# A change to a kernel

A Trainium2 kernel in Tile. Each change is traced through the code before it is run; then its result is given, and at the end why.

## The inputs

From the reference program:

~~~python
kernel_name = 'mk_prb_d2_jaxref_r4_b881b1'
~~~

The reference program's inputs, by name, type and shape:

~~~text
L0_attn_x: float32 [2, 2048, 256]
L0_attn_W_in: float32 [768, 256]
L0_attn_W_out: float32 [256, 256]
L0_attn_W_g1: float32 [128, 256]
L0_attn_W_g2: float32 [256, 128]
L0_attn_ln_w: float32 [256]
L0_ffn_weight: float32 [256, 256]
L0_ffn_bias: float32 [256]
L1_attn_Wq: float32 [256, 256]
L1_attn_bq: float32 [256]
L1_attn_Wk: float32 [256, 256]
L1_attn_bk: float32 [256]
L1_attn_Wv: float32 [256, 256]
L1_attn_bv: float32 [256]
L1_attn_Wf: float32 [256, 256]
L1_attn_bf: float32 [256]
L1_ffn_gate_W: float32 [8, 256]
L1_ffn_W_gate: float32 [8, 1024, 256]
L1_ffn_W_up: float32 [8, 1024, 256]
L1_ffn_W_down: float32 [8, 256, 1024]
~~~

## The kernel

This version passes the check below. Parts that the changes do not touch are left out, as marked.

~~~python
from contextlib import ExitStack
import numpy as np
import concourse.bass as bass
import concourse.tile as tile
from concourse import bass_isa, mybir
from concourse._compat import with_exitstack
F32 = mybir.dt.float32
BF16 = mybir.dt.bfloat16
I32 = mybir.dt.int32
AF = mybir.ActivationFunctionType
ALU = mybir.AluOpType
AX = mybir.AxisListType
PSUM = bass.MemoryType.PSUM
P = 128
B, N, E = 2, 2048, 256
NT = B * N // P
TPB = N // P
ST = 512
NSTRIP = B * N // ST
HG = 2
LEVELS = 7
LN_EPS = 1e-5
H1, HD, HR = 16, 16, 32
NG = H1 // 4
CENTER = N // 2
NEG_INF = -1.0e9
NE, FF = 8, 1024
NFC = FF // P
SINKHORN_ITERS = 20
def layernorm(nc, pool, dst, src, eps, expo):
    n = src.shape[1]
    st = pool.tile([P, n, 6], F32, tag="ln_st", name="ln_st")
    mv = pool.tile([P, n, 2], F32, tag="ln_mv", name="ln_mv")
    for c in range(n):
        nc.vector.bn_stats(st[:, c, :], src[:, c, :])
    for c in range(n):
        nc.vector.bn_aggr(mv[:, c, :], st[:, c, :])
    ve = pool.tile([P, n], F32, tag="ln_ve", name="ln_ve")
    nc.vector.tensor_scalar(ve, mv[:, :, 1], eps, None, ALU.add)
    rstd = pool.tile([P, n], F32, tag="ln_rstd", name="ln_rstd")
    nc.gpsimd.tensor_tensor(rstd, ve, expo[:, :n], ALU.pow)
    for c in range(n):
        nc.vector.tensor_scalar(
            dst[:, c, :], src[:, c, :], mv[:, c, 0:1], rstd[:, c : c + 1], ALU.subtract, ALU.mult
        )
def mx_dequantised(nc, pool, src):
    n = src.shape[1] * E
    nb = n // 32
    def blocks(t):
        return t.rearrange("p (b k) -> p b k", k=32)
    def work(name, dt=F32):
        return pool.tile([P, n], dt, tag=f"mx_{name}", name=f"mx_{name}")
    x = src.rearrange("p c e -> p (c e)")
    amax = pool.tile([P, nb], F32, tag="mx_amax", name="mx_amax")
    nc.vector.tensor_reduce(amax, blocks(x), AX.X, ALU.max, apply_absolute_value=True)
    scale = pool.tile([P, nb], F32, tag="mx_scale", name="mx_scale")
    nc.vector.tensor_scalar(scale, amax, 1.0 / 7.5, 1e-30, ALU.mult, ALU.max)
    rscale = pool.tile([P, nb], F32, tag="mx_rscale", name="mx_rscale")
    nc.vector.reciprocal(rscale, scale)
    nscale = pool.tile([P, nb], F32, tag="mx_nscale", name="mx_nscale")
# ... lines 61 to 70 left out
    r = work("r")
    nc.vector.scalar_tensor_tensor(r, pw, 1.5 * 2.0**20, v, ALU.mult, ALU.add)
    nr = work("nr")
    nc.vector.scalar_tensor_tensor(nr, pw, 1.5 * 2.0**20, r, ALU.mult, ALU.subtract)
    nc.gpsimd.tensor_tensor(r, nr, v, ALU.add)
    nc.vector.scalar_tensor_tensor(r, r, -16.0, pw, ALU.mult, ALU.is_ge)
    nc.gpsimd.tensor_tensor(r, r, pw, ALU.mult)
    nc.vector.scalar_tensor_tensor(nr, r, 0.125, nr, ALU.mult, ALU.add)
    nc.gpsimd.tensor_tensor(
        blocks(v), blocks(nr), nscale.unsqueeze(2).to_broadcast([P, nb, 32]), ALU.mult
    )
    return v.rearrange("p (c e) -> p c e", e=E)
@with_exitstack
def two_layers(ctx: ExitStack, tc: tile.TileContext, a: dict, out: bass.AP):
    nc = tc.nc
    x_in = a["x"].rearrange("b n e -> (b n) e").rearrange("(t p) e -> p t e", p=P)
    out_v = out.rearrange("b n e -> (b n) e").rearrange("(t p) e -> p t e", p=P)
    const = ctx.enter_context(tc.tile_pool(name="const", bufs=1))
    keep = ctx.enter_context(tc.tile_pool(name="keep", bufs=1))
    def load(name, shape, view=None, eng=None, dt=F32):
        t = const.tile(shape, dt, tag=name, name=name)
        (eng or nc.sync).dma_start(out=t, in_=view if view is not None else a[name])
        return t
    ident = load("ident", [P, P])
    expo = const.tile([P, 4], F32, tag="expo", name="expo")
    nc.vector.memset(expo, -0.5)
    ones_row = const.tile([1, P], F32, tag="ones_row", name="ones_row")
    nc.vector.memset(ones_row, 1.0)
    ones_mat = const.tile([P, P], F32, tag="ones_mat", name="ones_mat")
    nc.vector.memset(ones_mat, 1.0)
    gwT = load("gwT", [P, 2, NE], a["gwT"].rearrange("(c p) e -> p c e", p=P), nc.scalar)
    acc = keep.tile([P, NT, E], F32, tag="acc", name="acc")
    xn2T = keep.tile([P, 2, B * N], F32, tag="xn2T", name="xn2T")
    la = keep.tile([P, NT, NE], F32, tag="la", name="la")
    layer0(tc, a, x_in, acc, xn2T, la, ident, expo, ones_row, gwT)
    weights = layer1_attention(tc, a, acc, xn2T, la, keep, ident, ones_row, ones_mat)
    layer1_experts(tc, a, out_v, acc, xn2T, weights)
@with_exitstack
def layer0(ctx, tc, a, x_in, acc, xn2T, la, ident, expo, ones_row, gwT):
    nc = tc.nc
    w = ctx.enter_context(tc.tile_pool(name="l0w", bufs=1))
    p1 = ctx.enter_context(tc.tile_pool(name="l0p1", bufs=1))
    p2 = ctx.enter_context(tc.tile_pool(name="l0p2", bufs=2))
    ps_a = ctx.enter_context(tc.tile_pool(name="l0ps_a", bufs=2, space=PSUM))
    ps_m = ctx.enter_context(tc.tile_pool(name="l0ps_m", bufs=2, space=PSUM))
    ps_s = ctx.enter_context(tc.tile_pool(name="l0ps_s", bufs=2, space=PSUM))
    def load_x(s):
        nc.sync.dma_start(out=acc[:, 4 * s : 4 * s + 4, :], in_=x_in[:, 4 * s : 4 * s + 4, :])
    def load(name, shape, view, eng, dt=F32):
        t = w.tile(shape, dt, tag=name, name=name)
        eng.dma_start(out=t, in_=view)
        return t
    load_x(0)
    winT = load("winT", [P, 2, 3 * E], a["winT"].rearrange("(c p) o -> p c o", p=P), nc.scalar)
    wq_nat = load("ffnw", [P, 2, E], a["ffnw"].rearrange("(c p) k -> p c k", p=P), nc.sync)
    wg1T = load("wg1T", [P, 2, P], a["wg1T"].rearrange("(c p) o -> p c o", p=P), nc.scalar)
    wg2T = load("wg2T", [P, E], a["wg2T"], nc.scalar)
# ... lines 128 to 131 left out
    def transposed(dst, src, scale=None):
        for e in range(2):
            ps = ps_m.tile([P, 4, P], F32, tag="mm", name="tr")
            for c in range(4):
                nc.tensor.transpose(ps[:, c, :], src[:, c, e * P : (e + 1) * P], ident)
            flat = ps.rearrange("p c t -> p (c t)")
            if scale is not None:
                nc.vector.tensor_scalar(dst[:, e, :], flat, scale[:, e : e + 1], None, ALU.mult)
            else:
                nc.scalar.copy(dst[:, e, :], flat)
    wd = mx_dequantised(nc, p1, wq_nat)
    wdT = w.tile([P, 2, E], F32, tag="wdT", name="wdT")
    for e in range(2):
        ps = ps_m.tile([P, 2, P], F32, tag="mm", name="wtr")
# ... lines 146 to 151 left out
    for s in range(NSTRIP):
        x = acc[:, 4 * s : 4 * s + 4, :]
        xn = p2.tile([P, 4, E], F32, tag="xn", name="xn", bufs=1)
        layernorm(nc, p2, xn, x, LN_EPS, expo)
        xnT = p2.tile([P, 2, ST], F32, tag="xnT", name="xnT")
        transposed(xnT, xn)
        q = p2.tile([P, HG, ST], F32, tag="q", name="q")
        f = p2.tile([P, HG, ST], F32, tag="f", name="f")
        for h in range(HG):
            ps = ps_m.tile([P, ST], F32, tag="mm", name="q_ps")
# ... lines 162 to 166 left out
            sg = p2.tile([P, ST], F32, tag="sg", name="sg")
            nc.scalar.activation(sg, ps, AF.Sigmoid)
            nc.vector.tensor_tensor(q[:, h, :], sg, ps, ALU.mult)
            ps = ps_m.tile([P, ST], F32, tag="mm", name="f_ps")
# ... lines 171 to 176 left out
        k = p2.tile([P, HG, ST], F32, tag="k", name="k")
        nc.vector.tensor_scalar(k, f, -1.0, 1.0, ALU.mult, ALU.add)
        v = p2.tile([P, 4, E], F32, tag="v", name="v")
        for c2 in range(2):
            ps = ps_m.tile([P, 2, E], F32, tag="mm", name="v_ps")
# ... lines 182 to 189 left out
        g1T = p2.tile([P, ST], F32, tag="g1T", name="g1T", bufs=1)
        ps = ps_m.tile([P, ST], F32, tag="mm", name="g1_ps")
# ... lines 192 to 194 left out
        gate = p2.tile([P, 4, E], F32, tag="gate", name="gate", bufs=1)
        for c2 in range(2):
            ps = ps_m.tile([P, 2, E], F32, tag="mm", name="g_ps")
# ... lines 198 to 204 left out
        xdT = p2.tile([P, 2, ST], F32, tag="xdT", name="xdT", bufs=1)
        transposed(xdT, xd)
        rr = p2.tile([P, HG, ST], F32, tag="rr", name="rr")
        nc.gpsimd.memset(rr, 1.0)
        attn = p2.tile([P, HG * 4, P], F32, tag="attn", name="attn", bufs=1)
# ... lines 210 to 212 left out
        def products(ql, kl, level):
            ps = ps_a.tile([P, HG * 4, P], F32, tag="a", name="a_ps")
            for hc in range(HG * 4):
                h, c = divmod(hc, 4)
                nc.tensor.matmul(
                    ps[:, hc, :], lhsT=kl[:, h, c * P : (c + 1) * P],
                    rhs=ql[:, h, c * P : (c + 1) * P], start=True, stop=True,
                )
            nc.vector.copy_predicated(
                attn, lvl[:, level : level + 1, :].to_broadcast([P, HG * 4, P]), ps
            )
        products(q, k, 0)
        for level in range(LEVELS + 1):
            hb = 1 << level
            qf = p2.tile([P, HG, ST], F32, tag="qf", name="qf")
            nc.vector.tensor_tensor(qf, q, f, ALU.mult)
            kr = k
            if level:
                kr = p2.tile([P, HG, ST], F32, tag="kr", name="kr")
# ... lines 232 to 246 left out
        og = p2.tile([P, 4, E], F32, tag="og", name="og", bufs=1)
        for c in range(4):
            cs = slice(c * P, (c + 1) * P)
            if s % (NSTRIP // B) == 0 and c == 0:
                state = p2.tile([P, HG, P], F32, tag="state", name="state")
                nc.vector.memset(state, 0.0)
            o_ps = ps_s.tile([P, HG, P], F32, tag="sm", name="o_ps")
# ... lines 254 to 267 left out
            kt_ps = ps_s.tile([P, HG, P], F32, tag="sm", name="kt_ps")
            for h in range(HG):
                nc.tensor.transpose(kt_ps[:, h, :], kr[:, h, cs], ident)
            kt = p2.tile([P, HG, P], F32, tag="kt", name="kt")
            nc.scalar.copy(kt, kt_ps)
            ds_ps = ps_s.tile([P, HG, P], F32, tag="sm", name="ds_ps")
# ... lines 274 to 278 left out
            new = p2.tile([P, HG, P], F32, tag="state", name="state")
# ... lines 280 to 286 left out
        onT = p2.tile([P, 2, ST], F32, tag="onT", name="onT", bufs=1)
        transposed(onT, og, lnw)
        for c2 in range(2):
            ps = ps_m.tile([P, 2, E], F32, tag="mm", name="y_ps")
            for c in range(2):
                ct = c2 * 2 + c
                ts = slice(ct * P, (ct + 1) * P)
                for e in range(2):
                    nc.tensor.matmul(
                        ps[:, c, :], lhsT=onT[:, e, ts], rhs=woutT[:, e, :],
                        start=e == 0, stop=False,
                    )
                for e in range(2):
                    nc.tensor.matmul(
                        ps[:, c, :], lhsT=xdT[:, e, ts], rhs=wdT[:, e, :], start=False, stop=False
                    )
                nc.tensor.matmul(ps[:, c, :], lhsT=ones_row, rhs=ffnb, start=False, stop=True)
            t0 = 4 * s + 2 * c2
            nc.vector.tensor_tensor(
                acc[:, t0 : t0 + 2, :], x[:, 2 * c2 : 2 * c2 + 2, :], ps, ALU.add
            )
        xn2 = p2.tile([P, 4, E], F32, tag="xn2", name="xn2", bufs=1)
        layernorm(nc, p2, xn2, acc[:, 4 * s : 4 * s + 4, :], LN_EPS, expo)
        transposed(xn2T[:, :, s * ST : (s + 1) * ST], xn2)
        lg_ps = ps_m.tile([P, 4, NE], F32, tag="mm", name="lg_ps")
        for c in range(4):
            ts = slice(s * ST + c * P, s * ST + (c + 1) * P)
            for e in range(2):
                nc.tensor.matmul(
                    lg_ps[:, c, :], lhsT=xn2T[:, e, ts], rhs=gwT[:, e, :],
                    start=e == 0, stop=e == 1,
                )
        nc.scalar.mul(la[:, 4 * s : 4 * s + 4, :], lg_ps, -20.0)
class Sinkhorn:
    def __init__(self, nc, pool, psum, la, ones_mat):
        self.nc, self.pool, self.psum, self.la, self.ones_mat = nc, pool, psum, la, ones_mat
        self.done = 0
        self.csum = None
    def exp(self):
        ex = self.pool.tile([P, NT, NE], F32, tag="sk_ex", name="sk_ex")
        self.nc.scalar.activation(ex, self.la, AF.Exp)
        return ex
    def take(self, t, axis):
        t = t.unsqueeze(axis).to_broadcast([P, NT, NE])
        self.nc.vector.tensor_tensor(self.la, self.la, t, ALU.subtract)
    def rows(self):
        nc, pool, la, exp, take = self.nc, self.pool, self.la, self.exp, self.take
        if self.done == SINKHORN_ITERS:
            return
        first = self.done == 0
        if first:
            rmax = pool.tile([P, NT], F32, tag="sk_r", name="sk_r")
            nc.vector.tensor_reduce(rmax, la, AX.X, ALU.max)
            take(rmax, 2)
        ex = exp()
        rsum = pool.tile([P, NT], F32, tag="sk_r", name="sk_r")
        nc.vector.tensor_reduce(rsum, ex, AX.X, ALU.add)
        rlog = pool.tile([P, NT], F32, tag="sk_r", name="sk_r")
        nc.scalar.activation(rlog, rsum, AF.Ln)
        take(rlog, 2)
        if first:
            cmax = pool.tile([P, NE], F32, tag="sk_c", name="sk_c")
            nc.vector.tensor_reduce(cmax, la.rearrange("p t e -> p e t"), AX.X, ALU.max)
            gmax = pool.tile([P, NE], F32, tag="sk_c", name="sk_c")
            nc.gpsimd.partition_all_reduce(gmax, cmax, P, bass_isa.ReduceOp.max)
            take(gmax, 1)
        ex = exp()
        self.csum = pool.tile([P, NE], F32, tag="sk_c", name="sk_c")
        nc.vector.tensor_reduce(self.csum, ex.rearrange("p t e -> p e t"), AX.X, ALU.add)
    def columns(self):
        nc = self.nc
        if self.csum is None:
            return
        total = self.psum.tile([P, NE], F32, tag="mm", name="sk_ps")
        nc.tensor.matmul(total, lhsT=self.ones_mat, rhs=self.csum, start=True, stop=True)
        clog = self.pool.tile([P, NE], F32, tag="sk_c", name="sk_c")
        nc.scalar.activation(clog, total, AF.Ln)
        self.take(clog, 1)
        self.csum = None
        self.done += 1
    def weights(self, dst, before):
        while self.done < SINKHORN_ITERS:
            self.rows()
            self.columns()
        nc, pool = self.nc, self.pool
        pi = pool.tile([P, NT, NE], F32, tag="sk_ex", name="sk_pi")
        nc.scalar.activation(pi, self.la, AF.Exp)
        shape = [P, NT, NE, NE]
        mine = pi.unsqueeze(3).to_broadcast(shape)
        other = pi.unsqueeze(2).to_broadcast(shape)
        beaten = pool.tile(shape, F32, tag="sk_beaten", name="sk_beaten", bufs=1)
        equal = pool.tile(shape, F32, tag="sk_equal", name="sk_equal", bufs=1)
        nc.vector.tensor_tensor(beaten, other, mine, ALU.is_gt)
        nc.vector.tensor_tensor(equal, other, mine, ALU.is_equal)
        flat = [P, NT, NE * NE]
        equal_f = equal.rearrange("p t e j -> p t (e j)")
        nc.vector.tensor_tensor(
            equal_f, equal_f, before.unsqueeze(1).to_broadcast(flat), ALU.mult
        )
        nc.vector.tensor_tensor(beaten, beaten, equal, ALU.add)
        rank = pool.tile([P, NT, NE], F32, tag="sk_rank", name="sk_rank", bufs=1)
        nc.vector.tensor_reduce(rank, beaten, AX.X, ALU.add)
        part = pool.tile([P, NT, NE], F32, tag="sk_part", name="sk_part", bufs=1)
        for r, to in ((0, dst), (1, part)):
            nc.vector.tensor_scalar(to, rank, float(r), None, ALU.is_equal)
            nc.vector.tensor_tensor(
                to, to, pi[:, :, r : r + 1].to_broadcast([P, NT, NE]), ALU.mult
            )
        nc.vector.tensor_tensor(dst, dst, part, ALU.add)
@with_exitstack
def layer1_attention(ctx, tc, a, acc, xn2T, la, keep, ident, ones_row, ones_mat):
    nc = tc.nc
    w = ctx.enter_context(tc.tile_pool(name="l1w", bufs=1))
    p2 = ctx.enter_context(tc.tile_pool(name="l1p2", bufs=2))
    ps_sc = ctx.enter_context(tc.tile_pool(name="l1ps_sc", bufs=2, space=PSUM))
    ps_o = ctx.enter_context(tc.tile_pool(name="l1ps_o", bufs=2, space=PSUM))
    ps_m = ctx.enter_context(tc.tile_pool(name="l1ps_m", bufs=2, space=PSUM))
    def load(name, shape, view, eng):
        t = w.tile(shape, F32, tag=name, name=name)
        eng.dma_start(out=t, in_=view)
        return t
    wq = load("wq", [P, 2, NG * P], a["wq"].rearrange("(c p) o -> p c o", p=P), nc.sync)
    wk = load("wk", [P, 2, NG * P], a["wk"].rearrange("(c p) o -> p c o", p=P), nc.scalar)
    wv = load("wv", [P, 2, NG * P], a["wv"].rearrange("(c p) o -> p c o", p=P), nc.sync)
    wf = load("wf", [P, NG, E], a["wf"].rearrange("(g p) o -> p g o", p=P), nc.scalar)
    qrows = load("qrows", [2, NG * P], a["qrows"], nc.sync)
    krows = load("krows", [2, NG * P], a["krows"], nc.scalar)
    vrow = load("vrow", [1, NG * P], a["vrow"], nc.sync)
    pos = load("pos", [2, N], a["pos"], nc.scalar)
    bf = load("bf", [1, E], a["bf"].unsqueeze(0), nc.sync)
    sel = load("sel", [P, P], a["sel"], nc.scalar)
    before = load("before", [P, NE * NE], a["before"], nc.sync)
    mask32 = load("mask", [P, 2, P], a["mask"], nc.scalar)
    mask = w.tile([P, 2, P], BF16, tag="mask_bf", name="mask_bf")
    nc.vector.tensor_copy(mask, mask32)
    ident_bf = w.tile([P, P], BF16, tag="ident_bf", name="ident_bf")
    nc.vector.tensor_copy(ident_bf, ident)
    nmax = []
    for i in range(2):
        t = w.tile([P, 4, HR], F32, tag=f"nmax{i}", name=f"nmax{i}")
        nc.vector.memset(t, 0.0)
        nmax.append(t)
    router = Sinkhorn(nc, p2, ps_m, la, ones_mat)
    weights = keep.tile([P, NT, NE], F32, tag="weights", name="weights")
    def project(b, g):
        gs = slice(g * P, (g + 1) * P)
        qa = p2.tile([P, N], F32, tag="qa", name="qa")
        ka = p2.tile([P, N], F32, tag="ka", name="ka")
        for n in range(N // ST):
            ns = slice(n * ST, (n + 1) * ST)
            ts = slice(b * N + n * ST, b * N + (n + 1) * ST)
            for dst, wm, rows in ((qa, wq, qrows), (ka, wk, krows)):
                ps = ps_m.tile([P, ST], F32, tag="mm", name="qk_ps")
                for e in range(2):
                    nc.tensor.matmul(
                        ps, lhsT=wm[:, e, gs], rhs=xn2T[:, e, ts], start=e == 0, stop=False
                    )
                nc.tensor.matmul(ps, lhsT=rows[:, gs], rhs=pos[:, ns], start=False, stop=True)
                if dst is qa:
                    nc.scalar.mul(dst[:, ns], ps, HD**-0.5)
                else:
                    nc.vector.tensor_copy(dst[:, ns], ps)
        va = p2.tile([P, TPB, P], F32, tag="va", name="va")
        for k4 in range(TPB // 4):
            ps = ps_m.tile([P, 4, P], F32, tag="mm", name="v_ps")
            for c in range(4):
                t0 = b * N + (k4 * 4 + c) * P
                for e in range(2):
                    nc.tensor.matmul(
                        ps[:, c, :], lhsT=xn2T[:, e, t0 : t0 + P], rhs=wv[:, e, gs],
                        start=e == 0, stop=False,
                    )
                nc.tensor.matmul(ps[:, c, :], lhsT=ones_row, rhs=vrow[:, gs], start=False, stop=True)
            nc.scalar.copy(va[:, k4 * 4 : k4 * 4 + 4, :], ps)
        return qa, ka, va
    pending = []
    def flush():
        while pending:
            qa, q0, nm = pending.pop(0)
            ps = ps_m.tile([P, P], F32, tag="mm", name="nm_ps")
            nc.tensor.transpose(ps, nm.rearrange("p h r -> p (h r)"), ident)
            nc.vector.tensor_tensor(qa[:, q0 : q0 + P], qa[:, q0 : q0 + P], ps, ALU.add)
    def maxima(g, qt, qa, ka):
        forward = g < NG // 2
        for qs in range(4):
# ... lines 472 to 474 left out
            mx = p2.tile([P, 4, N // ST], F32, tag="mx", name="mx")
            for n, kc in enumerate(chunks):
# ... lines 477 to 479 left out
                for pair in range(2):
                    sc = ps_sc.tile([P, 2, ST], F32, tag="sc", name="sc_max")
# ... lines 482 to 503 left out
    def attend(g, qt, qa, ka, va):
        forward = g < NG // 2
        o_ps = ps_o.tile([P, ST], F32, tag="o", name="o_ps")
        kbs = list(range(qt * 4 + 4)) if forward else list(range(TPB - 1, qt * 4 - 1, -1))
        late = []
        def weighted_sum(n, kb, c0, c1, pt):
            for h in range(4):
                hs = slice(h * HR, (h + 1) * HR)
                nc.tensor.matmul(
                    o_ps[hs, c0:c1], lhsT=va[:, kb, hs], rhs=pt[:, h, c0:c1],
                    start=n == 0, stop=n == len(kbs) - 1,
                )
        for n, kb in enumerate(kbs):
            ks = slice(kb * P, (kb + 1) * P)
            c0, c1, diag = 0, ST, kb // 4 == qt
            d0 = (kb % 4) * P
            if diag:
                c0, c1 = (d0, ST) if forward else (0, d0 + P)
            pt = p2.tile([P, 4, ST], F32, tag="pt", name="pt", bufs=3)
            for pair in range(2):
                sc = ps_sc.tile([P, 2, ST], F32, tag="sc", name="sc_exp")
                for j in range(2):
                    hs = slice((pair * 2 + j) * HR, (pair * 2 + j + 1) * HR)
                    nc.tensor.matmul(
                        sc[:, j, c0:c1], lhsT=ka[hs, ks], rhs=qa[hs, qt * ST + c0 : qt * ST + c1],
                        start=True, stop=not diag,
                    )
                if diag:
                    for j in range(2):
                        nc.tensor.matmul(
                            sc[:, j, d0 : d0 + P], lhsT=ident_bf,
                            rhs=mask[:, 1 if forward else 0, :], start=False, stop=True,
                        )
                nc.scalar.activation(
                    pt[:, pair * 2 : pair * 2 + 2, c0:c1], sc[:, :, c0:c1], AF.Exp
                )
            late.append((n, kb, c0, c1, pt))
            if n:
                weighted_sum(*late.pop(0))
        weighted_sum(*late.pop(0))
        o_sb = p2.tile([P, ST], F32, tag="o_sb", name="o_sb")
        nc.vector.tensor_copy(o_sb, o_ps)
        return o_sb
    def normalise(o_sb):
        den = ps_m.tile([P, ST], F32, tag="mm", name="den")
        nc.tensor.matmul(den, lhsT=sel, rhs=o_sb, start=True, stop=True)
        rden = p2.tile([P, ST], F32, tag="rden", name="rden")
        nc.vector.reciprocal(rden, den)
        nc.gpsimd.tensor_tensor(o_sb, o_sb, rden, ALU.mult)
    def project_out(b, g, qt, o_sb):
        for q2 in range(2):
            ps = ps_m.tile([P, 2, E], F32, tag="mm", name="y_ps")
            for c in range(2):
                cs = slice((q2 * 2 + c) * P, (q2 * 2 + c + 1) * P)
                nc.tensor.matmul(
                    ps[:, c, :], lhsT=o_sb[:, cs], rhs=wf[:, g, :], start=True, stop=g > 0
                )
                if g == 0:
                    nc.tensor.matmul(ps[:, c, :], lhsT=ones_row, rhs=bf, start=False, stop=True)
            t0 = b * TPB + qt * 4 + q2 * 2
            nc.vector.tensor_tensor(acc[:, t0 : t0 + 2, :], acc[:, t0 : t0 + 2, :], ps, ALU.add)
    steps = [(b, g, qt) for b in range(B) for g in range(NG) for qt in range(N // ST)]
    operands = {}
    def prepare(n):
        b, g, qt = steps[n]
        if qt == 0:
            operands[b, g] = project(b, g)
        maxima(g, qt, *operands[b, g][:2])
    prepare(0)
    left = None
    for n, (b, g, qt) in enumerate(steps):
        if n + 1 < len(steps):
            prepare(n + 1)
        flush()
        if left is not None:
            normalise(left[-1])
        router.rows()
        o_sb = attend(g, qt, *operands[b, g])
        router.columns()
        if left is not None:
            project_out(*left)
        left = (b, g, qt, o_sb)
    normalise(left[-1])
    project_out(*left)
    router.weights(weights, before)
    return weights
@with_exitstack
def layer1_experts(ctx, tc, a, out_v, acc, xn2T, weights):
    nc = tc.nc
    wp = ctx.enter_context(tc.tile_pool(name="moew", bufs=2))
    p2 = ctx.enter_context(tc.tile_pool(name="moe", bufs=2))
    ps_h = ctx.enter_context(tc.tile_pool(name="moeps_h", bufs=2, space=PSUM))
    ps_y = ctx.enter_context(tc.tile_pool(name="moeps_y", bufs=2, space=PSUM))
    def load_expert(e):
        wg = wp.tile([P, 2, FF], F32, tag="wg", name="wg")
        wu = wp.tile([P, 2, FF], F32, tag="wu", name="wu")
        wd = wp.tile([P, NFC, E], F32, tag="wd", name="wd")
        nc.sync.dma_start(out=wg, in_=a["wgateT"][e].rearrange("(c p) f -> p c f", p=P))
        nc.sync.dma_start(out=wu, in_=a["wupT"][e].rearrange("(c p) f -> p c f", p=P))
        nc.sync.dma_start(out=wd, in_=a["wdownT"][e].rearrange("(c p) d -> p c d", p=P))
        return wg, wu, wd
    nxt = load_expert(0)
    for e in range(NE):
        wg, wu, wd = nxt
        if e + 1 < NE:
            nxt = load_expert(e + 1)
        for s in range(NSTRIP):
            ts = slice(s * ST, (s + 1) * ST)
            hT = p2.tile([P, NFC, ST], F32, tag="hT", name="hT")
            for fc in range(NFC):
                fs = slice(fc * P, (fc + 1) * P)
                g_ps = ps_h.tile([P, ST], F32, tag="g", name="g_ps")
                u_ps = ps_h.tile([P, ST], F32, tag="u", name="u_ps")
                for ps, wm in ((g_ps, wg), (u_ps, wu)):
                    for c in range(2):
                        nc.tensor.matmul(
                            ps, lhsT=wm[:, c, fs], rhs=xn2T[:, c, ts], start=c == 0, stop=c == 1
                        )
                sg = p2.tile([P, ST], F32, tag="sg", name="sg", bufs=3)
                nc.scalar.activation(sg, g_ps, AF.Silu)
                nc.vector.tensor_tensor(hT[:, fc, :], sg, u_ps, ALU.mult)
            for c in range(4):
                t = 4 * s + c
                y_ps = ps_y.tile([P, E], F32, tag="y", name="y_ps")
                for fc in range(NFC):
                    nc.tensor.matmul(
                        y_ps, lhsT=hT[:, fc, c * P : (c + 1) * P], rhs=wd[:, fc, :],
                        start=fc == 0, stop=fc == NFC - 1,
                    )
                nc.vector.scalar_tensor_tensor(
                    acc[:, t, :], y_ps, weights[:, t, e : e + 1], acc[:, t, :], ALU.mult, ALU.add
                )
            if e == NE - 1:
                nc.sync.dma_start(
                    out=out_v[:, 4 * s : 4 * s + 4, :], in_=acc[:, 4 * s : 4 * s + 4, :]
                )
def _constants():
    f32 = np.float32
    c = {"ident": np.eye(P, dtype=f32)}
    s, t = np.arange(P)[:, None], np.arange(P)[None, :]
    lvl = np.zeros((P, LEVELS + 1, P), np.int32)
    lvl[:, 0, :] = s == t
    for n in range(LEVELS):
        lvl[:, n + 1, :] = ((s >> (n + 1)) == (t >> (n + 1))) & ((s >> n) % 2 == 0) & ((t >> n) % 2 == 1)
    c["lvl"] = lvl
    mask = np.zeros((P, 2, P), f32)
    mask[:, 0, :][t > s] = NEG_INF
    mask[:, 1, :][t < s] = NEG_INF
    c["mask"] = mask
    c["pos"] = np.stack([np.arange(N) - CENTER, np.ones(N)]).astype(f32)
    sel = np.zeros((P, P), f32)
    for h in range(4):
        sel[h * HR + HD, h * HR : (h + 1) * HR] = 1.0
    c["sel"] = sel
    c["before"] = np.tile((np.arange(NE)[None, :] < np.arange(NE)[:, None]).reshape(1, -1), (P, 1)).astype(f32)
    return c
def _alibi_rows():
    half = H1 // 2
    base = np.float32(24.0 ** (1.0 / half))
    slopes = (np.float32(1.0) / base ** np.arange(1, half + 1, dtype=np.float32)).astype(np.float32)
    high = (slopes.view(np.int32) & np.int32(~0xFFF)).view(np.float32)
    low = slopes - high
    q, k = np.zeros((2, H1, HR), np.float32), np.zeros((2, H1, HR), np.float32)
    inv = np.float32(HD**0.5)
    for h in range(H1):
        sign = np.float32(1.0 if h < half else -1.0)
        for r, part in ((0, high[h % half]), (2, low[h % half])):
            q[0, h, r] = -sign * part * inv
            k[1, h, r] = 1.0
            q[1, h, r + 1] = inv
            k[0, h, r + 1] = sign * part
        k[1, h, 20] = 1.0
    return q, k
def _heads(w, at):
    out = np.zeros((w.shape[0], H1, HR), w.dtype)
    out[:, :, at : at + HD] = w.reshape(w.shape[0], H1, HD)
    return out.reshape(w.shape[0], H1 * HR)
def kernel(**inputs):
    import concourse.bacc as bacc
    from concourse.bass_utils import run_bass_kernel_spmd
    i = {k: np.asarray(v) for k, v in inputs.items()}
    q_rows, k_rows = _alibi_rows()
    q_rows[1, :, 4 : 4 + HD] = i["L1_attn_bq"].reshape(H1, HD)
    k_rows[1, :, 4 : 4 + HD] = i["L1_attn_bk"].reshape(H1, HD)
    v_row = np.zeros((1, H1, HR), np.float32)
    v_row[0, :, 0:HD] = i["L1_attn_bv"].reshape(H1, HD)
    v_row[0, :, HD] = 1.0
    arrays = {
        "x": i["L0_attn_x"],
        "winT": i["L0_attn_W_in"].T,
        "woutT": i["L0_attn_W_out"].T,
        "wg1T": i["L0_attn_W_g1"].T,
        "wg2T": i["L0_attn_W_g2"].T,
        "lnw": i["L0_attn_ln_w"],
        "ffnw": i["L0_ffn_weight"],
        "ffnb": i["L0_ffn_bias"],
        "wq": _heads(i["L1_attn_Wq"], 4),
        "wk": _heads(i["L1_attn_Wk"], 4),
        "wv": _heads(i["L1_attn_Wv"], 0),
        "wf": _heads(i["L1_attn_Wf"].T, 0).T,
        "qrows": q_rows.reshape(2, -1),
        "krows": k_rows.reshape(2, -1),
        "vrow": v_row.reshape(1, -1),
        "bf": i["L1_attn_bf"],
        "gwT": i["L1_ffn_gate_W"].T,
        "wgateT": i["L1_ffn_W_gate"].transpose(0, 2, 1),
        "wupT": i["L1_ffn_W_up"].transpose(0, 2, 1),
        "wdownT": i["L1_ffn_W_down"].transpose(0, 2, 1),
        **_constants(),
    }
    nc = bacc.Bacc("TRN2", target_bir_lowering=False, num_devices=1)
    sent, aps = {}, {}
    for name, v in arrays.items():
        v = np.ascontiguousarray(v)
        sent[f"in_{name}"] = v
        aps[name] = nc.dram_tensor(
            f"in_{name}", v.shape, mybir.dt.from_np(v.dtype), kind="ExternalInput"
        ).ap()
    out = nc.dram_tensor("out", (B, N, E), F32, kind="ExternalOutput").ap()
    with tile.TileContext(nc) as tc:
        two_layers(tc, aps, out)
    r = run_bass_kernel_spmd(nc, [sent], core_ids=[0])
    return r.results[0]["out"]
~~~

## The check

Each version is built for the chip and then run in the instruction-level simulator with its race detector on. The run must end, and the outputs must be finite and agree with the reference within bounds. A version can fail by a data race, a semaphore race, a deadlock, NaN or inf, wrong values, a read of memory that it has not written, or a refusal by the build. The simulator fills memory that was never written with NaN and refuses most reads of bytes that still belong to an earlier tile. Tile gives a tile its slot at its first write; tiles of one tag take their slots in the order in which the code first writes them, while other ready work may be reordered; a deadlock over slots is found when the kernel is built. The race detector takes semaphore waits and drains, with what follows from them, as order. Queue order serves between TensorE's matmuls and transposes, except in the row-tile case below; on another engine it does not order a compute instruction's write after an earlier compute instruction's read, whatever the distance. It also counts as data races, when nothing orders them, two engines on one PSUM bank and 32-partition quadrant, reads included; two matmuls from different row tiles of one tiling mode into one bank and quadrant; and two Pool instructions in which different Q7 cores both read or both write the same 16 partitions, the cores being counted from each operand's start partition. A wait on an engine's compute instruction covers its earlier compute instructions. Most reads of SBUF or PSUM bytes last written under another tensor's name are refused, padding included.

## Change 1, to the kernel above

~~~diff
--- before.py
+++ after.py
@@ -26,6 +26,10 @@
 NEG_INF = -1.0e9
 NE, FF = 8, 1024
 NFC = FF // P
+BS = 256
+NBLK = (2 * B * N + NE * (BS - 1)) // BS
+SPARE = B * N
+RW = E + NE + 1
 SINKHORN_ITERS = 20
 def layernorm(nc, pool, dst, src, eps, expo):
     n = src.shape[1]
@@ -84,7 +88,7 @@
 def two_layers(ctx: ExitStack, tc: tile.TileContext, a: dict, out: bass.AP):
     nc = tc.nc
     x_in = a["x"].rearrange("b n e -> (b n) e").rearrange("(t p) e -> p t e", p=P)
-    out_v = out.rearrange("b n e -> (b n) e").rearrange("(t p) e -> p t e", p=P)
+    out_v = out[0 : B * N, :].rearrange("(t p) e -> p t e", p=P)
     const = ctx.enter_context(tc.tile_pool(name="const", bufs=1))
     keep = ctx.enter_context(tc.tile_pool(name="keep", bufs=1))
     def load(name, shape, view=None, eng=None, dt=F32):
@@ -102,11 +106,41 @@
     acc = keep.tile([P, NT, E], F32, tag="acc", name="acc")
     xn2T = keep.tile([P, 2, B * N], F32, tag="xn2T", name="xn2T")
     la = keep.tile([P, NT, NE], F32, tag="la", name="la")
-    layer0(tc, a, x_in, acc, xn2T, la, ident, expo, ones_row, gwT)
-    weights = layer1_attention(tc, a, acc, xn2T, la, keep, ident, ones_row, ones_mat)
-    layer1_experts(tc, a, out_v, acc, xn2T, weights)
+    dram = ctx.enter_context(tc.tile_pool(name="dram", bufs=1, space=bass.MemoryType.DRAM))
+    table = dram.tile([NBLK * BS, RW], F32, tag="table", name="table")
+    normed = dram.tile([B * N, E], F32, tag="normed", name="normed")
+    normed_v = normed.rearrange("(t p) e -> p t e", p=P)
+    layer0(tc, a, x_in, acc, xn2T, normed_v, la, ident, expo, ones_row, gwT)
+    later = ctx.enter_context(tc.tile_pool(name="later", bufs=1))
+    def load_later(name, shape):
+        t = later.tile(shape, F32, tag=name, name=name)
+        nc.sync.dma_start(out=t, in_=a[name])
+        return t
+    tri = load_later("tri", [P, P])
+    pidx = load_later("pidx", [P, 1])
+    bidx = load_later("bidx", [P, NBLK, NE])
+    eidx = load_later("eidx", [P, NBLK, NE])
+    spare = later.tile([P, RW], F32, tag="spare", name="spare")
+    nc.gpsimd.memset(spare, 0.0)
+    nc.vector.tensor_scalar(spare[:, E + NE : E + NE + 1], pidx, float(SPARE), None, ALU.add)
+    nc.scalar.dma_start(out=out[SPARE:, :], in_=spare[:, 0:E])
+    nc.scalar.dma_start(
+        out=table.rearrange("(n p) r -> p n r", p=P),
+        in_=spare.unsqueeze(1).to_broadcast([P, NBLK * BS // P, RW]),
+    )
+    mine = later.tile([P, NBLK, NE], F32, tag="mine", name="mine")
+    wrow = later.tile([P, NBLK], I32, tag="wrow", name="wrow")
+    def place(pool, psum, weights, first, second):
+        places = place_tokens(
+            nc, pool, psum, ones_mat, tri, pidx, bidx, eidx, first, second, mine, wrow
+        )
+        send_rows(nc, pool, a, normed_v, table, weights, places)
+    layer1_attention(tc, a, acc, xn2T, la, ident, ones_row, ones_mat, place)
+    for s in range(NSTRIP):
+        nc.sync.dma_start(out=out_v[:, 4 * s : 4 * s + 4, :], in_=acc[:, 4 * s : 4 * s + 4, :])
+    layer1_experts(tc, a, out, table, ident, mine, wrow)
 @with_exitstack
-def layer0(ctx, tc, a, x_in, acc, xn2T, la, ident, expo, ones_row, gwT):
+def layer0(ctx, tc, a, x_in, acc, xn2T, normed_v, la, ident, expo, ones_row, gwT):
     nc = tc.nc
     w = ctx.enter_context(tc.tile_pool(name="l0w", bufs=1))
     p1 = ctx.enter_context(tc.tile_pool(name="l0p1", bufs=1))
@@ -307,6 +341,7 @@
             )
         xn2 = p2.tile([P, 4, E], F32, tag="xn2", name="xn2", bufs=1)
         layernorm(nc, p2, xn2, acc[:, 4 * s : 4 * s + 4, :], LN_EPS, expo)
+        nc.sync.dma_start(out=normed_v[:, 4 * s : 4 * s + 4, :], in_=xn2)
         transposed(xn2T[:, :, s * ST : (s + 1) * ST], xn2)
         lg_ps = ps_m.tile([P, 4, NE], F32, tag="mm", name="lg_ps")
         for c in range(4):
@@ -364,18 +399,15 @@
         self.take(clog, 1)
         self.csum = None
         self.done += 1
-    def weights(self, dst, before):
-        while self.done < SINKHORN_ITERS:
-            self.rows()
-            self.columns()
+    def weights(self, dst, first, second, before):
         nc, pool = self.nc, self.pool
         pi = pool.tile([P, NT, NE], F32, tag="sk_ex", name="sk_pi")
         nc.scalar.activation(pi, self.la, AF.Exp)
         shape = [P, NT, NE, NE]
         mine = pi.unsqueeze(3).to_broadcast(shape)
         other = pi.unsqueeze(2).to_broadcast(shape)
-        beaten = pool.tile(shape, F32, tag="sk_beaten", name="sk_beaten", bufs=1)
-        equal = pool.tile(shape, F32, tag="sk_equal", name="sk_equal", bufs=1)
+        beaten = pool.tile(shape, BF16, tag="sk_beaten", name="sk_beaten", bufs=1)
+        equal = pool.tile(shape, BF16, tag="sk_equal", name="sk_equal", bufs=1)
         nc.vector.tensor_tensor(beaten, other, mine, ALU.is_gt)
         nc.vector.tensor_tensor(equal, other, mine, ALU.is_equal)
         flat = [P, NT, NE * NE]
@@ -387,14 +419,14 @@
         rank = pool.tile([P, NT, NE], F32, tag="sk_rank", name="sk_rank", bufs=1)
         nc.vector.tensor_reduce(rank, beaten, AX.X, ALU.add)
         part = pool.tile([P, NT, NE], F32, tag="sk_part", name="sk_part", bufs=1)
-        for r, to in ((0, dst), (1, part)):
-            nc.vector.tensor_scalar(to, rank, float(r), None, ALU.is_equal)
+        for r, mark, to in ((0, first, dst), (1, second, part)):
+            nc.vector.tensor_scalar(mark, rank, float(r), None, ALU.is_equal)
             nc.vector.tensor_tensor(
-                to, to, pi[:, :, r : r + 1].to_broadcast([P, NT, NE]), ALU.mult
+                to, mark, pi[:, :, r : r + 1].to_broadcast([P, NT, NE]), ALU.mult
             )
         nc.vector.tensor_tensor(dst, dst, part, ALU.add)
 @with_exitstack
-def layer1_attention(ctx, tc, a, acc, xn2T, la, keep, ident, ones_row, ones_mat):
+def layer1_attention(ctx, tc, a, acc, xn2T, la, ident, ones_row, ones_mat, place):
     nc = tc.nc
     w = ctx.enter_context(tc.tile_pool(name="l1w", bufs=1))
     p2 = ctx.enter_context(tc.tile_pool(name="l1p2", bufs=2))
@@ -427,7 +459,9 @@
         nc.vector.memset(t, 0.0)
         nmax.append(t)
     router = Sinkhorn(nc, p2, ps_m, la, ones_mat)
-    weights = keep.tile([P, NT, NE], F32, tag="weights", name="weights")
+    weights, first, second = (
+        w.tile([P, NT, NE], F32, tag=name, name=name) for name in ("weights", "first", "second")
+    )
     def project(b, g):
         gs = slice(g * P, (g + 1) * P)
         qa = p2.tile([P, N], F32, tag="qa", name="qa")
@@ -519,7 +553,7 @@
             d0 = (kb % 4) * P
             if diag:
                 c0, c1 = (d0, ST) if forward else (0, d0 + P)
-            pt = p2.tile([P, 4, ST], F32, tag="pt", name="pt", bufs=3)
+            pt = p2.tile([P, 4, ST], F32, tag="pt", name="pt")
             for pair in range(2):
                 sc = ps_sc.tile([P, 2, ST], F32, tag="sc", name="sc_exp")
                 for j in range(2):
@@ -580,63 +614,174 @@
         router.rows()
         o_sb = attend(g, qt, *operands[b, g])
         router.columns()
+        if n + 1 == SINKHORN_ITERS:
+            router.weights(weights, first, second, before)
+            place(p2, ps_m, weights, first, second)
         if left is not None:
             project_out(*left)
         left = (b, g, qt, o_sb)
     normalise(left[-1])
     project_out(*left)
-    router.weights(weights, before)
-    return weights
+def place_tokens(nc, pool, psum, ones_mat, tri, pidx, bidx, eidx, first, second, mine, wrow):
+    def tile_(name, shape, dt=F32, tag=None):
+        return pool.tile(shape, dt, tag=tag or name, name=name, bufs=2 if tag == "sk_ex" else 1)
+    both = tile_("both", [P, NT, NE], tag="sk_rank")
+    nc.vector.tensor_tensor(both, first, second, ALU.add)
+    flat = both.rearrange("p t e -> p (t e)")
+    in_front = psum.tile([P, 2, NT * NE], F32, tag="mm", name="place_ps")
+    nc.tensor.matmul(in_front[:, 0, :], lhsT=tri, rhs=flat, start=True, stop=True)
+    nc.tensor.matmul(in_front[:, 1, :], lhsT=ones_mat, rhs=flat, start=True, stop=True)
+    upto = tile_("upto0", [P, NT, NE], tag="sk_ex")
+    nc.scalar.copy(upto.rearrange("p t e -> p (t e)"), in_front[:, 1, :])
+    step = 1
+    while step < NT:
+        more = tile_(f"upto{step}", [P, NT, NE], tag="sk_ex")
+        nc.vector.tensor_copy(more[:, 0:step, :], upto[:, 0:step, :])
+        nc.vector.tensor_tensor(more[:, step:, :], upto[:, step:, :], upto[:, : NT - step, :], ALU.add)
+        upto, step = more, 2 * step
+    count = upto[:, NT - 1, :]
+    number = tile_("number", [P, NE], I32)
+    nc.vector.tensor_scalar(number, count, float(BS - 1), None, ALU.add)
+    nc.vector.tensor_scalar(number, number, BS.bit_length() - 1, None, ALU.logical_shift_right)
+    blocks = tile_("blocks", [P, NE])
+    nc.vector.tensor_copy(blocks, number)
+    end = tile_("end", [P, NE])
+    nc.vector.tensor_copy(end, blocks)
+    for step in (1, 2, 4):
+        more = tile_(f"end{step}", [P, NE])
+        nc.vector.tensor_copy(more[:, 0:step], end[:, 0:step])
+        nc.vector.tensor_tensor(more[:, step:], end[:, step:], end[:, : NE - step], ALU.add)
+        end = more
+    start = tile_("start", [P, NE])
+    nc.vector.tensor_tensor(start, end, blocks, ALU.subtract)
+    nc.vector.tensor_scalar(start, start, float(BS), None, ALU.mult)
+    place = tile_("place", [P, NT, NE], tag="sk_part")
+    nc.vector.tensor_tensor(
+        place.rearrange("p t e -> p (t e)"), upto.rearrange("p t e -> p (t e)"),
+        in_front[:, 0, :], ALU.add,
+    )
+    nc.vector.tensor_tensor(
+        place.rearrange("p t e -> p (t e)"), place.rearrange("p t e -> p (t e)"),
+        in_front[:, 1, :], ALU.subtract,
+    )
+    nc.vector.tensor_tensor(
+        place, place, start.unsqueeze(1).to_broadcast([P, NT, NE]), ALU.add
+    )
+    places = []
+    for name, mark in (("place0", first), ("place1", second)):
+        own = tile_(f"{name}_own", [P, NT, NE], tag="sk_beaten")
+        nc.vector.tensor_tensor(own, place, mark, ALU.mult)
+        at = tile_(f"{name}_at", [P, NT])
+        nc.vector.tensor_reduce(at, own, AX.X, ALU.add)
+        to = tile_(name, [P, NT], I32)
+        nc.vector.tensor_copy(to, at)
+        places.append(to)
+    ended = tile_("ended", [P, NBLK, NE], tag="sk_equal")
+    nc.vector.tensor_tensor(ended, end.unsqueeze(1).to_broadcast([P, NBLK, NE]), bidx, ALU.is_le)
+    expert = tile_("expert", [P, NBLK])
+    nc.vector.tensor_reduce(expert, ended, AX.X, ALU.add)
+    nc.vector.tensor_scalar(expert, expert, float(NE - 1), None, ALU.min)
+    nc.vector.tensor_tensor(
+        mine, eidx, expert.unsqueeze(2).to_broadcast([P, NBLK, NE]), ALU.is_equal
+    )
+    row = tile_("row", [P, NBLK])
+    nc.vector.tensor_scalar(row, expert, float(P), pidx, ALU.mult, ALU.add)
+    nc.vector.tensor_copy(wrow, row)
+    return places
+def send_rows(nc, pool, a, normed_v, table, weights, places):
+    for s in range(NSTRIP):
+        ts = slice(4 * s, 4 * s + 4)
+        rows = pool.tile([P, 4, RW], F32, tag="rows", name="rows")
+        nc.sync.dma_start(out=rows[:, :, 0:E], in_=normed_v[:, ts, :])
+        nc.vector.tensor_copy(rows[:, :, E : E + NE], weights[:, ts, :])
+        nc.sync.dma_start(out=rows[:, :, E + NE : E + NE + 1], in_=a["number"][:, ts, :])
+        for c in range(4):
+            for to in places:
+                nc.gpsimd.indirect_dma_start(
+                    out=table, in_=rows[:, c, :], in_offset=None,
+                    out_offset=bass.IndirectOffsetOnAxis(
+                        ap=to[:, 4 * s + c : 4 * s + c + 1], axis=0
+                    ),
+                )
 @with_exitstack
-def layer1_experts(ctx, tc, a, out_v, acc, xn2T, weights):
+def layer1_experts(ctx, tc, a, out, table, ident, mine, wrow):
     nc = tc.nc
     wp = ctx.enter_context(tc.tile_pool(name="moew", bufs=2))
     p2 = ctx.enter_context(tc.tile_pool(name="moe", bufs=2))
-    ps_h = ctx.enter_context(tc.tile_pool(name="moeps_h", bufs=2, space=PSUM))
+    ps_h = ctx.enter_context(tc.tile_pool(name="moeps_h", bufs=4, space=PSUM))
     ps_y = ctx.enter_context(tc.tile_pool(name="moeps_y", bufs=2, space=PSUM))
-    def load_expert(e):
-        wg = wp.tile([P, 2, FF], F32, tag="wg", name="wg")
-        wu = wp.tile([P, 2, FF], F32, tag="wu", name="wu")
-        wd = wp.tile([P, NFC, E], F32, tag="wd", name="wd")
-        nc.sync.dma_start(out=wg, in_=a["wgateT"][e].rearrange("(c p) f -> p c f", p=P))
-        nc.sync.dma_start(out=wu, in_=a["wupT"][e].rearrange("(c p) f -> p c f", p=P))
-        nc.sync.dma_start(out=wd, in_=a["wdownT"][e].rearrange("(c p) d -> p c d", p=P))
-        return wg, wu, wd
-    nxt = load_expert(0)
-    for e in range(NE):
-        wg, wu, wd = nxt
-        if e + 1 < NE:
-            nxt = load_expert(e + 1)
-        for s in range(NSTRIP):
-            ts = slice(s * ST, (s + 1) * ST)
-            hT = p2.tile([P, NFC, ST], F32, tag="hT", name="hT")
+    ps_t = ctx.enter_context(tc.tile_pool(name="moeps_t", bufs=2, space=PSUM))
+    NC = BS // P
+    def load_weights(b):
+        w = wp.tile([P, 2 * FF + 2 * FF + NFC * E], F32, tag="w", name="w")
+        nc.gpsimd.indirect_dma_start(
+            out=w, out_offset=None, in_=a["wall"],
+            in_offset=bass.IndirectOffsetOnAxis(ap=wrow[:, b : b + 1], axis=0),
+        )
+        return (
+            w[:, 0 : 2 * FF].rearrange("p (c f) -> p c f", c=2),
+            w[:, 2 * FF : 4 * FF].rearrange("p (c f) -> p c f", c=2),
+            w[:, 4 * FF :].rearrange("p (c d) -> p c d", c=NFC),
+        )
+    def load_rows(b):
+        xb = p2.tile([P, NC, RW], F32, tag="xb", name="xb")
+        nc.sync.dma_start(
+            out=xb, in_=table[b * BS : (b + 1) * BS, :].rearrange("(c p) r -> p c r", p=P)
+        )
+        ps = ps_t.tile([P, 2, BS], F32, tag="tr", name="tr")
+        for e in range(2):
+            for c in range(NC):
+                nc.tensor.transpose(
+                    ps[:, e, c * P : (c + 1) * P], xb[:, c, e * P : (e + 1) * P], ident
+                )
+        xT = p2.tile([P, 2, BS], F32, tag="xT", name="xT")
+        nc.scalar.copy(xT, ps)
+        by = p2.tile([P, NC, NE], F32, tag="by", name="by")
+        nc.vector.tensor_tensor(
+            by, xb[:, :, E : E + NE], mine[:, b : b + 1, :].to_broadcast([P, NC, NE]), ALU.mult
+        )
+        wt = p2.tile([P, NC], F32, tag="wt", name="wt")
+        nc.vector.tensor_reduce(wt, by, AX.X, ALU.add)
+        to = p2.tile([P, NC], I32, tag="to", name="to")
+        nc.vector.tensor_copy(to, xb[:, :, E + NE])
+        return xT, wt, to
+    def hidden(xT, wg, wu):
+        hT = p2.tile([P, NFC, BS], F32, tag="hT", name="hT")
+        for fc in range(NFC):
+            fs = slice(fc * P, (fc + 1) * P)
+            ps = ps_h.tile([P, 2, BS], F32, tag="h", name="gu_ps")
+            for j, wm in enumerate((wg, wu)):
+                for c in range(2):
+                    nc.tensor.matmul(
+                        ps[:, j, :], lhsT=wm[:, c, fs], rhs=xT[:, c, :], start=c == 0, stop=c == 1
+                    )
+            sg = p2.tile([P, BS], F32, tag="sg", name="sg", bufs=3)
+            nc.scalar.activation(sg, ps[:, 0, :], AF.Silu)
+            nc.vector.tensor_tensor(hT[:, fc, :], sg, ps[:, 1, :], ALU.mult)
+        return hT
+    def add_rows(hT, wd, wt, to):
+        ps = ps_y.tile([P, NC, E], F32, tag="y", name="y_ps")
+        y = p2.tile([P, NC, E], F32, tag="y", name="y")
+        for c in range(NC):
             for fc in range(NFC):
-                fs = slice(fc * P, (fc + 1) * P)
-                g_ps = ps_h.tile([P, ST], F32, tag="g", name="g_ps")
-                u_ps = ps_h.tile([P, ST], F32, tag="u", name="u_ps")
-                for ps, wm in ((g_ps, wg), (u_ps, wu)):
-                    for c in range(2):
-                        nc.tensor.matmul(
-                            ps, lhsT=wm[:, c, fs], rhs=xn2T[:, c, ts], start=c == 0, stop=c == 1
-                        )
-                sg = p2.tile([P, ST], F32, tag="sg", name="sg", bufs=3)
-                nc.scalar.activation(sg, g_ps, AF.Silu)
-                nc.vector.tensor_tensor(hT[:, fc, :], sg, u_ps, ALU.mult)
-            for c in range(4):
-                t = 4 * s + c
-                y_ps = ps_y.tile([P, E], F32, tag="y", name="y_ps")
-                for fc in range(NFC):
-                    nc.tensor.matmul(
-                        y_ps, lhsT=hT[:, fc, c * P : (c + 1) * P], rhs=wd[:, fc, :],
-                        start=fc == 0, stop=fc == NFC - 1,
-                    )
-                nc.vector.scalar_tensor_tensor(
-                    acc[:, t, :], y_ps, weights[:, t, e : e + 1], acc[:, t, :], ALU.mult, ALU.add
-                )
-            if e == NE - 1:
-                nc.sync.dma_start(
-                    out=out_v[:, 4 * s : 4 * s + 4, :], in_=acc[:, 4 * s : 4 * s + 4, :]
-                )
+                nc.tensor.matmul(
+                    ps[:, c, :], lhsT=hT[:, fc, c * P : (c + 1) * P], rhs=wd[:, fc, :],
+                    start=fc == 0, stop=fc == NFC - 1,
+                )
+            nc.vector.tensor_scalar(y[:, c, :], ps[:, c, :], wt[:, c : c + 1], None, ALU.mult)
+            nc.gpsimd.indirect_dma_start(
+                out=out, out_offset=bass.IndirectOffsetOnAxis(ap=to[:, c : c + 1], axis=0),
+                in_=y[:, c, :], in_offset=None, compute_op=ALU.add,
+            )
+    late = None
+    for b in range(NBLK):
+        wg, wu, wd = load_weights(b)
+        xT, wt, to = load_rows(b)
+        hT = hidden(xT, wg, wu)
+        if late is not None:
+            add_rows(*late)
+        late = (hT, wd, wt, to)
+    add_rows(*late)
 def _constants():
     f32 = np.float32
     c = {"ident": np.eye(P, dtype=f32)}
@@ -655,6 +800,11 @@
     for h in range(4):
         sel[h * HR + HD, h * HR : (h + 1) * HR] = 1.0
     c["sel"] = sel
+    c["tri"] = (s < t).astype(f32)
+    c["pidx"] = np.arange(P, dtype=f32)[:, None]
+    c["number"] = (np.arange(NT)[None, :, None] * P + np.arange(P)[:, None, None]).astype(f32)
+    blocks = np.arange(NBLK)[None, :, None], np.arange(NE)[None, None, :]
+    c["bidx"], c["eidx"] = (np.broadcast_to(v, (P, NBLK, NE)).astype(f32) for v in blocks)
     c["before"] = np.tile((np.arange(NE)[None, :] < np.arange(NE)[:, None]).reshape(1, -1), (P, 1)).astype(f32)
     return c
 def _alibi_rows():
@@ -678,6 +828,8 @@
     out = np.zeros((w.shape[0], H1, HR), w.dtype)
     out[:, :, at : at + HD] = w.reshape(w.shape[0], H1, HD)
     return out.reshape(w.shape[0], H1 * HR)
+def _by_partition(w):
+    return w.reshape(NE, -1, P, w.shape[2]).transpose(0, 2, 1, 3).reshape(NE * P, -1)
 def kernel(**inputs):
     import concourse.bacc as bacc
     from concourse.bass_utils import run_bass_kernel_spmd
@@ -706,9 +858,13 @@
         "vrow": v_row.reshape(1, -1),
         "bf": i["L1_attn_bf"],
         "gwT": i["L1_ffn_gate_W"].T,
-        "wgateT": i["L1_ffn_W_gate"].transpose(0, 2, 1),
-        "wupT": i["L1_ffn_W_up"].transpose(0, 2, 1),
-        "wdownT": i["L1_ffn_W_down"].transpose(0, 2, 1),
+        "wall": np.concatenate(
+            [
+                _by_partition(i[f"L1_ffn_W_{name}"].transpose(0, 2, 1))
+                for name in ("gate", "up", "down")
+            ],
+            axis=1,
+        ),
         **_constants(),
     }
     nc = bacc.Bacc("TRN2", target_bir_lowering=False, num_devices=1)
@@ -719,8 +875,8 @@
         aps[name] = nc.dram_tensor(
             f"in_{name}", v.shape, mybir.dt.from_np(v.dtype), kind="ExternalInput"
         ).ap()
-    out = nc.dram_tensor("out", (B, N, E), F32, kind="ExternalOutput").ap()
+    out = nc.dram_tensor("out", (SPARE + P, E), F32, kind="ExternalOutput").ap()
     with tile.TileContext(nc) as tc:
         two_layers(tc, aps, out)
     r = run_bass_kernel_spmd(nc, [sent], core_ids=[0])
-    return r.results[0]["out"]
+    return r.results[0]["out"][:SPARE].reshape(B, N, E)
~~~

### Trace

1. The hunks in order.
- Constants: `BS` = 256, `NBLK` = (8192 + 2040) // 256 = 39, `SPARE` = 4096, `RW` = 265.
- `out_v` views rows 0..4095 of a [4224, 256] `out`.
- `two_layers`: DRAM tiles `table` [9984, 265] and `normed`; SBUF pool `later`; prefill of `table` and `out[SPARE:]`; `acc` stored before the experts.
- `layer0` stores `xn2` to `normed_v`.
- `Sinkhorn.weights`: no finishing loop, bf16 `beaten`/`equal`, marks `first`/`second`.
- `weights` moves to `l1w`, beside the new `first` and `second`; `pt` drops to 2 slots.
- At n = 19: `router.weights`, `place_tokens`, `send_rows`.
- `layer1_experts`: gathered weights, row blocks, scatter-add into `out`.
- Host: new constants, `wall`, sliced output.

2. Does attention fit in SBUF? Bytes per partition, tiles rounded up to 32.
- `const` 1632.
- `keep` 32768 + 32768 + 1024 = 66560.
- `later` 512 + 32 + 3×1248 + 1088 + 160 = 5536.
- `l1w` 4×4096 + 3×2048 + 8192 (`pos`) + 1024 + 512 + 256 + 1024 + 512 + 256 + 1024 + 3072 = 38400.
- `l1p2`: `qa`, `ka`, `va` 49152; `pt` 16384; `o_sb`, `rden` 8192; `sk_ex` 2048; `sk_r`, `sk_c`, `mx` 448; `sk_beaten`, `sk_equal` 8192; `sk_rank`, `sk_part` 2048; `rows` 2×4256 = 8512; small placement tiles about 1056; total 96032.
- Sum 208160 B. The Trainium skill, "SBUF — State Buffer", gives about 208 KiB usable, so about 4,700 B remain.
- Part of `maxima` is left out, so any tile there is uncounted. The passing total was 209536 B (third `pt` slot +8192, fp32 compare tiles +8192, `weights` in `keep`), larger than the new one, so it fits.

3. Does `pt` with 2 slots deadlock? `pt`0 is written at n=0 and `pt`1 at n=1, then `weighted_sum(0)` is issued. `pt`2 takes slot 0 after `weighted_sum(0)`, which needs only `pt`0, `va` and `o_ps`. At the last trip the trailing `weighted_sum(*late.pop(0))` reads the newest tile. At most two tiles are live, so no cycle forms.

4. Sinkhorn count. Each step runs `rows()` and `columns()`, so after n = 19 `done` is 20. Later `rows()` calls return and `csum` stays None. The bf16 tiles hold 0 or 1 exactly; ties are broken by `before`, so `rank` is a permutation and each token has one `first` and one different `second`.

5. Reused tags in `place_tokens`.
- `both` follows `rank`, whose last reader wrote `second`. `place` follows `part`, last read by `dst + part`.
- `own` follows `beaten` twice, each reduced before the next; `ended` (1248 B) follows `equal`.
- `sk_ex`: `sk_pi`, `upto0`, `upto1` … `upto16` alternate over two slots, each from `upto1` on reading only its predecessor. `upto0` and `sk_pi` coexist legally.
- The `end` chain uses separate tags `end`, `end1`, `end2`, `end4`.
- `in_front` is 2×256×4 = 2048 B, one bank under tag `mm`. No other `mm` tile is pending at that point, and its readers need no later `mm` tile. Both groups are single `start=True` matmuls, and a later start clears bits, not data. The ScalarE copy feeds `upto`, which precedes the VectorE PSUM reads, each with one PSUM input.

6. Placement arithmetic. `tri[s,t] = s<t` as `lhsT` counts partitions in front. `place` = inclusive prefix + in-front − own tile total + `start`, which is unique per (token, expert). With counts of 1024 each, `blocks` = 1279>>8 = 4 and `end` = 4, 8 … 32. Expert 1 starts at row 1024; blocks 32..38 give `expert` = 8, clamped to 7. The worst case is Σ⌈count/256⌉ ≤ 39, so rows stay below 9984. The shift is int32 in and out on exact integers; the other int conversions are `tensor_copy` of whole numbers below 2^24. `row` = expert×128 + p ≤ 1023 lies within `wall`'s 1024 rows.

7. Who writes each byte before it is read?
- `spare` is fully memset, then column 264 becomes 4096 + p.
- The prefill writes table row n×128 + p, 78 rows per partition, with the partition dim leading and the broadcast on the source side.
- `load_rows` reads row b×256 + c×128 + p on partition p, so a padding row carries target 4096 + p, zero data and zero weight.
- `rows` columns 0:256, 256:264 and 264 have three writers covering 265. `number` is t×128 + p, matching `out_v`.
- The `number` DMA has a last dim of size 1, which lowers to single-element descriptors, 512 per DMA, far below the descriptor limit.
- `normed` is written for all 8 strips. `mine` and `wrow` live in `later`, which outlasts attention.

8. DRAM ordering, the riskiest part. `table` and `normed` are pool tiles, so prefill, 64 scatters and the block reads are ordered by Tile's access history. Are the scatter-adds into `out` ordered after the `acc` stores and against each other? `out` is a plain DRAM tensor. The Trainium skill, "DMA: Bandwidth & Descriptors", warns that an accumulating DMA loses writes landing beside it and that a shared queue gives no order. A token appears in two blocks, and spare rows are hit by every padded chunk, so order is required. All accesses are traced in the one `TileContext` with `out=out` naming the whole tensor, which overlaps `out_v[...]` and `out[SPARE:, :]`; Tile draws write-after-write waits from such accesses. The Trainium skill does not say whether plain DRAM tensors are treated differently, which leaves a residual risk, not a shown fault. Within one scatter the 128 targets are distinct: distinct tokens of one expert, or 4096 + p.

9. Expert phase. PSUM: `h` 4×1, `y` 2×1, `tr` 2×1 = 8 banks, each tile 2048 B, after the attention pools close. In `gu_ps` the gate group finishes before the up group starts; `sg` orders the ScalarE read before the VectorE read, and Tile serializes same-bank pairs of two engines within a tile. SBUF: `w` 2×24576 plus about 36 KiB in `moe` plus 73728 is well inside.
Slots: `late` keeps `w`, `hT`, `wt`, `to` of block b−1 while block b is written. Block b+1's `w` waits for `add_rows(b-1)`, issued earlier, whose scatter depends on nothing from b+1. At b = 38 the final `add_rows` drains the rest.
Layout: `_by_partition` of [8,256,1024] gives p, (c f), 2048 wide; down gives 8×256. This matches the three views. `wt` selects `weights[token, expert]` through `mine`, so `out` = `acc` + two weighted terms, as before.

10. Weighing. Space, slots, indices and coverage close. The riskiest new access is the accumulating scatter into `out`, closed by `out=out` overlapping the earlier stores inside the traced context. A build refusal of an indirect or single-element DMA is possible but not shown by any line. The version is expected to pass.

Verdict before the run: it passes the check (chance of passing: 62 in 100).

### Result

The version passed the check.

## Why change 1 passed

A near version read memory that it had not written, or went out of bounds:

~~~text
RuntimeError: Attempt to read data for sbuf tensor rows_10138 (id: 1020) accessed memory that's potentially conflicting with
  - kt_3318 (line 305, id: 489)
~~~

From that version to this one:

~~~diff
--- before.py
+++ after.py
@@ -30,5 +30,5 @@
 NBLK = (2 * B * N + NE * (BS - 1)) // BS
 SPARE = B * N
-RW = E + NE + 2
+RW = E + NE + 1
 SINKHORN_ITERS = 20
 def layernorm(nc, pool, dst, src, eps, expo):
~~~

The tightest place is the scatter in `send_rows`. `rows` is allocated as `[P, 4, RW]` and is not memset, yet the indirect DMA reads whole rows: `in_=rows[:, c, :]`. Three writers fill it: `rows[:, :, 0:E]` (columns 0..255), `rows[:, :, E : E + NE]` (256..263) and `rows[:, :, E + NE : E + NE + 1]` (264). With `RW = E + NE + 1` = 265 they cover every column.

The near version has `RW = E + NE + 2` = 266, so column 265 of `rows` has no writer. Its message names a read of `rows_10138` conflicting with `kt_3318`, a `layer0` tile whose pool had closed and whose bytes lay under that slot. The message does not name the reader, but the scatter is the only instruction that reads `rows`. The rule comes from the check and shows in the message: most reads of bytes last written under another tensor's name are refused, padding included.

`spare` and `table` are also `RW` wide, but `nc.gpsimd.memset(spare, 0.0)` and the prefill write their full width, so only `rows` depends on the exact value. After the scatter, `load_rows` only copies column 265 from `table` into `xb`, which it fills at full width, and no printed line computes with that column, so the stale column would likely be harmless on a chip (not run).

The trace in hindsight. Step 7 decided it: "three writers covering 265".

False steps:
- Step 2: "The passing total was 209536 B … larger than the new one". Recounted: 1632 + 67584 + 35328 + 102848 = 207392 B, 768 B below the new 208160 B. The fit rests on the margin of about 4,700 B, with part of `maxima` left out; the build settles it.
- Step 6: "the other int conversions are `tensor_copy`". `number` is converted to I32 by a `tensor_scalar` add.
- Step 9: "about 36 KiB in `moe`". The sum is 32192 B.

Step 8 guessed that Tile orders accesses to the plain `out` tensor. The run reported no race and the build accepted the indirect and single-element DMAs; the chip was not run.

To carry over. When a change assembles an SBUF record tile from several partial writes and a DMA then reads it at full width, add up the written column ranges and compare them with the width constant; a spare column with no writer under that tile's name is refused.
